# Relu scratch buffers for the layer sums kept on the scalar engine, with waits on the sum counters before reuse

A Trainium2 kernel in raw Bass, reviewed for correctness before it was run.

## The reference

~~~python
import numpy as np
import jax
import jax.numpy as jnp
def _softmax(x, axis=-1):
    return jax.nn.softmax(x, axis=axis)
def _gelu(x):
    return jax.nn.gelu(x, approximate=True)
def _silu(x):
    return jax.nn.silu(x)
def _sigmoid(x):
    return jax.nn.sigmoid(x)
def _layernorm(x, axis=-1, eps=1e-05):
    m = jnp.mean(x, axis=axis, keepdims=True)
    v = jnp.var(x, axis=axis, keepdims=True)
    return (x - m) / jnp.sqrt(v + eps)
def _scatter_add(tgt, idx, src, axis=0):
    return tgt.at[idx].add(src)
def _segment_sum(src, seg, n):
    return jax.ops.segment_sum(src, seg, n)
kernel_name = 'mk_dlrm_tower_d1_rec_r8_58edbe'
def setup_inputs(seed: int=0):
    np.random.seed(seed)
    _w = jnp.asarray
    def _rec_inputs():
        import jax
        import jax.numpy as jnp
        _tk = jax.random.key(seed)
        dense_ctx = jax.random.normal(jax.random.fold_in(_tk, 190), (1024, 16), jnp.float32)
        ids = jnp.stack([jax.random.randint(jax.random.fold_in(_tk, 200 + f), (1024,), 0, v, jnp.int32) for f, v in enumerate([1000, 1000, 1000, 1250, 12500, 125000, 125000, 1250, 1000, 1250, 1250, 125000, 1000, 1000, 12500, 125000, 12500, 125000, 125000, 12500, 1250, 1000, 125000, 1000, 1000, 12500, 1250, 1000, 12500, 1000, 1000, 1000])], axis=1)
        tbl_0 = 0.05 * jax.random.normal(jax.random.fold_in(_tk, 500 + 0), (1000, 16), jnp.float32)
        tbl_1 = 0.05 * jax.random.normal(jax.random.fold_in(_tk, 500 + 1), (1000, 16), jnp.float32)
        tbl_2 = 0.05 * jax.random.normal(jax.random.fold_in(_tk, 500 + 2), (1000, 16), jnp.float32)
        tbl_3 = 0.05 * jax.random.normal(jax.random.fold_in(_tk, 500 + 3), (1250, 16), jnp.float32)
        tbl_4 = 0.05 * jax.random.normal(jax.random.fold_in(_tk, 500 + 4), (12500, 16), jnp.float32)
        tbl_5 = 0.05 * jax.random.normal(jax.random.fold_in(_tk, 500 + 5), (125000, 16), jnp.float32)
        tbl_6 = 0.05 * jax.random.normal(jax.random.fold_in(_tk, 500 + 6), (125000, 16), jnp.float32)
        tbl_7 = 0.05 * jax.random.normal(jax.random.fold_in(_tk, 500 + 7), (1250, 16), jnp.float32)
        tbl_8 = 0.05 * jax.random.normal(jax.random.fold_in(_tk, 500 + 8), (1000, 16), jnp.float32)
        tbl_9 = 0.05 * jax.random.normal(jax.random.fold_in(_tk, 500 + 9), (1250, 16), jnp.float32)
        tbl_10 = 0.05 * jax.random.normal(jax.random.fold_in(_tk, 500 + 10), (1250, 16), jnp.float32)
        tbl_11 = 0.05 * jax.random.normal(jax.random.fold_in(_tk, 500 + 11), (125000, 16), jnp.float32)
        tbl_12 = 0.05 * jax.random.normal(jax.random.fold_in(_tk, 500 + 12), (1000, 16), jnp.float32)
        tbl_13 = 0.05 * jax.random.normal(jax.random.fold_in(_tk, 500 + 13), (1000, 16), jnp.float32)
        tbl_14 = 0.05 * jax.random.normal(jax.random.fold_in(_tk, 500 + 14), (12500, 16), jnp.float32)
        tbl_15 = 0.05 * jax.random.normal(jax.random.fold_in(_tk, 500 + 15), (125000, 16), jnp.float32)
        tbl_16 = 0.05 * jax.random.normal(jax.random.fold_in(_tk, 500 + 16), (12500, 16), jnp.float32)
        tbl_17 = 0.05 * jax.random.normal(jax.random.fold_in(_tk, 500 + 17), (125000, 16), jnp.float32)
        tbl_18 = 0.05 * jax.random.normal(jax.random.fold_in(_tk, 500 + 18), (125000, 16), jnp.float32)
        tbl_19 = 0.05 * jax.random.normal(jax.random.fold_in(_tk, 500 + 19), (12500, 16), jnp.float32)
        tbl_20 = 0.05 * jax.random.normal(jax.random.fold_in(_tk, 500 + 20), (1250, 16), jnp.float32)
        tbl_21 = 0.05 * jax.random.normal(jax.random.fold_in(_tk, 500 + 21), (1000, 16), jnp.float32)
        tbl_22 = 0.05 * jax.random.normal(jax.random.fold_in(_tk, 500 + 22), (125000, 16), jnp.float32)
        tbl_23 = 0.05 * jax.random.normal(jax.random.fold_in(_tk, 500 + 23), (1000, 16), jnp.float32)
        tbl_24 = 0.05 * jax.random.normal(jax.random.fold_in(_tk, 500 + 24), (1000, 16), jnp.float32)
        tbl_25 = 0.05 * jax.random.normal(jax.random.fold_in(_tk, 500 + 25), (12500, 16), jnp.float32)
        tbl_26 = 0.05 * jax.random.normal(jax.random.fold_in(_tk, 500 + 26), (1250, 16), jnp.float32)
        tbl_27 = 0.05 * jax.random.normal(jax.random.fold_in(_tk, 500 + 27), (1000, 16), jnp.float32)
        tbl_28 = 0.05 * jax.random.normal(jax.random.fold_in(_tk, 500 + 28), (12500, 16), jnp.float32)
        tbl_29 = 0.05 * jax.random.normal(jax.random.fold_in(_tk, 500 + 29), (1000, 16), jnp.float32)
        tbl_30 = 0.05 * jax.random.normal(jax.random.fold_in(_tk, 500 + 30), (1000, 16), jnp.float32)
        tbl_31 = 0.05 * jax.random.normal(jax.random.fold_in(_tk, 500 + 31), (1000, 16), jnp.float32)
        _rk = jax.random.fold_in(_tk, 7)
        W_top1 = 0.0693375 * jax.random.normal(jax.random.fold_in(_tk, 801), (208, 512), jnp.float32)
        W_top2 = 0.0441942 * jax.random.normal(jax.random.fold_in(_tk, 802), (512, 256), jnp.float32)
        W_top3 = 0.0625 * jax.random.normal(jax.random.fold_in(_tk, 803), (256, 1), jnp.float32)
        b_top1 = jnp.zeros((512,), jnp.float32)
        b_top2 = jnp.zeros((256,), jnp.float32)
        return (dense_ctx, ids, tbl_0, tbl_1, tbl_2, tbl_3, tbl_4, tbl_5, tbl_6, tbl_7, tbl_8, tbl_9, tbl_10, tbl_11, tbl_12, tbl_13, tbl_14, tbl_15, tbl_16, tbl_17, tbl_18, tbl_19, tbl_20, tbl_21, tbl_22, tbl_23, tbl_24, tbl_25, tbl_26, tbl_27, tbl_28, tbl_29, tbl_30, tbl_31, W_top1, b_top1, W_top2, b_top2, W_top3)
    dense_ctx, ids, tbl_0, tbl_1, tbl_2, tbl_3, tbl_4, tbl_5, tbl_6, tbl_7, tbl_8, tbl_9, tbl_10, tbl_11, tbl_12, tbl_13, tbl_14, tbl_15, tbl_16, tbl_17, tbl_18, tbl_19, tbl_20, tbl_21, tbl_22, tbl_23, tbl_24, tbl_25, tbl_26, tbl_27, tbl_28, tbl_29, tbl_30, tbl_31, W_top1, b_top1, W_top2, b_top2, W_top3 = _rec_inputs()
    def _L0_rec_setup():
        import jax, jax.numpy as jnp
        import numpy as np
        B, M, D = (2048, 32, 16)
        LAYERS = [64, 64, 64]
        key = jax.random.key(seed)
        ks = jax.random.split(key, 4)
        inp = {'embeddings': jax.random.normal(ks[0], (B, M, D), dtype=jnp.float32)}
        hk_1 = M
        for i, hk in enumerate(LAYERS):
            scale = (2.0 / (M * hk_1 + hk)) ** 0.5
            inp[f'W{i}'] = jax.random.normal(ks[i + 1], (M, hk_1, hk), dtype=jnp.float32) * scale
            hk_1 = hk
        return inp
    _L0_rec_all = _L0_rec_setup()
    _L0_rec_in = {k: v for k, v in _L0_rec_all.items() if k in ('W0', 'W1', 'W2')}
    del _L0_rec_all
    return {'dense_ctx': dense_ctx, 'ids': ids, 'tbl_0': tbl_0, 'tbl_1': tbl_1, 'tbl_2': tbl_2, 'tbl_3': tbl_3, 'tbl_4': tbl_4, 'tbl_5': tbl_5, 'tbl_6': tbl_6, 'tbl_7': tbl_7, 'tbl_8': tbl_8, 'tbl_9': tbl_9, 'tbl_10': tbl_10, 'tbl_11': tbl_11, 'tbl_12': tbl_12, 'tbl_13': tbl_13, 'tbl_14': tbl_14, 'tbl_15': tbl_15, 'tbl_16': tbl_16, 'tbl_17': tbl_17, 'tbl_18': tbl_18, 'tbl_19': tbl_19, 'tbl_20': tbl_20, 'tbl_21': tbl_21, 'tbl_22': tbl_22, 'tbl_23': tbl_23, 'tbl_24': tbl_24, 'tbl_25': tbl_25, 'tbl_26': tbl_26, 'tbl_27': tbl_27, 'tbl_28': tbl_28, 'tbl_29': tbl_29, 'tbl_30': tbl_30, 'tbl_31': tbl_31, 'W_top1': W_top1, 'b_top1': b_top1, 'W_top2': W_top2, 'b_top2': b_top2, 'W_top3': W_top3, 'L0_rec_W0': _L0_rec_in['W0'], 'L0_rec_W1': _L0_rec_in['W1'], 'L0_rec_W2': _L0_rec_in['W2']}
def reference(dense_ctx, ids, tbl_0, tbl_1, tbl_2, tbl_3, tbl_4, tbl_5, tbl_6, tbl_7, tbl_8, tbl_9, tbl_10, tbl_11, tbl_12, tbl_13, tbl_14, tbl_15, tbl_16, tbl_17, tbl_18, tbl_19, tbl_20, tbl_21, tbl_22, tbl_23, tbl_24, tbl_25, tbl_26, tbl_27, tbl_28, tbl_29, tbl_30, tbl_31, W_top1, b_top1, W_top2, b_top2, W_top3, L0_rec_W0, L0_rec_W1, L0_rec_W2):
    import jax
    import jax.numpy as jnp
    def _L0_rec_ref(embeddings, W0, W1, W2):
        import jax, jax.numpy as jnp
        import numpy as np
        B, M, D = (2048, 32, 16)
        LAYERS = [64, 64, 64]
        x0 = embeddings
        xk = x0
        outs = []
        for W in (W0, W1, W2):
            xk = jax.nn.relu(jnp.einsum('bmd,bhd,mhk->bkd', x0, xk, W))
            outs.append(jnp.sum(xk, axis=2))
        return jnp.concatenate(outs, axis=1)
    e = jnp.stack([tbl_0[ids[:, 0]], tbl_1[ids[:, 1]], tbl_2[ids[:, 2]], tbl_3[ids[:, 3]], tbl_4[ids[:, 4]], tbl_5[ids[:, 5]], tbl_6[ids[:, 6]], tbl_7[ids[:, 7]], tbl_8[ids[:, 8]], tbl_9[ids[:, 9]], tbl_10[ids[:, 10]], tbl_11[ids[:, 11]], tbl_12[ids[:, 12]], tbl_13[ids[:, 13]], tbl_14[ids[:, 14]], tbl_15[ids[:, 15]], tbl_16[ids[:, 16]], tbl_17[ids[:, 17]], tbl_18[ids[:, 18]], tbl_19[ids[:, 19]], tbl_20[ids[:, 20]], tbl_21[ids[:, 21]], tbl_22[ids[:, 22]], tbl_23[ids[:, 23]], tbl_24[ids[:, 24]], tbl_25[ids[:, 25]], tbl_26[ids[:, 26]], tbl_27[ids[:, 27]], tbl_28[ids[:, 28]], tbl_29[ids[:, 29]], tbl_30[ids[:, 30]], tbl_31[ids[:, 31]]], axis=1)
    z = _L0_rec_ref(e, L0_rec_W0, L0_rec_W1, L0_rec_W2)
    z = z.reshape(z.shape[0], -1)
    h = jnp.concatenate([z, dense_ctx], axis=1)
    h = jnp.maximum(h @ W_top1 + b_top1, 0.0)
    h = jnp.maximum(h @ W_top2 + b_top2, 0.0)
    y = h @ W_top3
    return y
_drawn_inputs = setup_inputs
def setup_inputs(seed=0):
    import zlib
    import numpy as np
    out = dict(_drawn_inputs(seed))
    spreads = {'b_top1': (0.0, 2.0), 'b_top2': (0.0, 0.8)}
    factors = {'tbl_0': 8.0,
     'tbl_1': 8.0,
     'tbl_2': 8.0,
     'tbl_3': 8.0,
     'tbl_4': 8.0,
     'tbl_5': 8.0,
     'tbl_6': 8.0,
     'tbl_7': 8.0,
     'tbl_8': 8.0,
     'tbl_9': 8.0,
     'tbl_10': 8.0,
     'tbl_11': 8.0,
     'tbl_12': 8.0,
     'tbl_13': 8.0,
     'tbl_14': 8.0,
     'tbl_15': 8.0,
     'tbl_16': 8.0,
     'tbl_17': 8.0,
     'tbl_18': 8.0,
     'tbl_19': 8.0,
     'tbl_20': 8.0,
     'tbl_21': 8.0,
     'tbl_22': 8.0,
     'tbl_23': 8.0,
     'tbl_24': 8.0,
     'tbl_25': 8.0,
     'tbl_26': 8.0,
     'tbl_27': 8.0,
     'tbl_28': 8.0,
     'tbl_29': 8.0,
     'tbl_30': 8.0,
     'tbl_31': 8.0,
     'L0_rec_W0': 3.628,
     'L0_rec_W1': 8.0,
     'L0_rec_W2': 8.0,
     'dense_ctx': 7.79}
    for name, (base, spread) in spreads.items():
        noise = np.random.default_rng([zlib.crc32(name.encode()), seed]).standard_normal(out[name].shape)
        drawn = base * np.exp(spread * noise) if base else spread * noise
        out[name] = jnp.asarray(drawn.astype(out[name].dtype))
    for name, factor in factors.items():
        out[name] = (out[name] * factor).astype(out[name].dtype)
    return out
~~~

## The kernel before

This version failed with a data race:

~~~text
RaceCondition: Single-core race (core 0)
WRITE(relu_one) without proper synchronization with prior op WRITE(relu_one) which is Activation instruction #19, but this WRITE is only synchronized with Activation instructions through #12.
Prior Instruction I-2144 : ACT Activation out=[dt.float32@relu_one_set:[[16, 128], [1, 16]], dt.float32@z_set:[[1536, 128], [1, 1]]] in=[dt.float32@acc0_set:[[512, 128], [64, 4], [1, 4]], 0, 1, 0] func=ActivationFunctionType.Relu 
Current Instruction I-2145 : ACT Activation out=[dt.float32@relu_one_set:[[16, 128], [1, 16]], dt.float32@z_set+1:[[1536, 128], [1, 1]]] in=[dt.float32@acc0_set+4:[[512, 128], [64, 4], [1, 4]], 0, 1, 0] func=ActivationFunctionType.Relu 
~~~

~~~python
import concourse.bass as bass
from concourse import mybir
from contextlib import ExitStack
B, M, D, K = 1024, 32, 16, 64
P = 128
S = 64
N = S * D
BLK = N // 2
T = M * K // P
G = 4
GROUPS = T // G
J = 8
ROWS = 2 * M + 11
RING = 12
BUFFERS = 6
H1, H2 = 512, 256
HALVES = 2
UNITS = HALVES + (B - HALVES * S // 2) // S
LAST = UNITS - 1
COLS = B // 2
STEP = 4
RUN = P // STEP
BASE_ROW = M - 1
POOL_SLOTS = 4
EARLY = 2
AHEAD = 7
def half(u):
    return u < HALVES
def width(u):
    return N // 2 if half(u) else N
def fields(u):
    return J if half(u) else 2 * J
def z_at(u):
    return u * S // 4 if half(u) else (u - HALVES // 2) * S // 2
def samples(u):
    return width(u) // (2 * D)
def pool_tiles(layer, u):
    return () if (layer, u) in ((2, 0), (3, 0), (2, 1)) else (5, 6, 7)
def steps_of(layer, u):
    if layer == 1:
        return ((0, 1), (1, 1), (2, 1), (3, 1)) if u == 0 else ((0, 4),)
    second = 1 if pool_tiles(layer, u) else 4
    if layer == 2:
        return (0, 2), (2, 2), (4, second), (8, 4), (12, 2), (14, 2)
    return (0, 4), (4, second), (8, 4), (12, 2), (14, 2)
def order_of(layer, u):
    if not pool_tiles(layer, u):
        return [("step", i) for i in range(len(steps_of(layer, u)))]
    if layer == 2:
        return [("step", 0), ("step", 1), ("pool", 0), ("step", 2), ("pool", 1), ("pool", 2),
                ("step", 3), ("step", 4), ("step", 5)]
    return [("step", 0), ("step", 1), ("pool", 0), ("pool", 1), ("step", 2), ("pool", 2), ("step", 3),
            ("step", 4)]
CUT = 2
CUT_ORDER = ([("step", 0), ("step", 1), ("pool", 0), ("pool", 1), ("pool", 2)], [("step", 2), ("step", 3), ("step", 4)])
def sequence():
    def every(layer, u):
        return [(layer, u, i) for i in range(len(steps_of(layer, u)))]
    yield from every(1, 0)
    for u in range(LAST):
        yield from every(2, u)
        yield from every(1, u + 1)
        if u + 1 < LAST:
            yield from every(3, u)
    yield from every(3, LAST - 1)[:CUT]
    yield from every(2, LAST)
    yield from every(3, LAST - 1)[CUT:]
    yield from every(3, LAST)
def places():
    out, owner, at, made = {}, [0] * RING, 0, 0
    for number, (layer, u, i) in enumerate(sequence()):
        count = steps_of(layer, u)[i][1]
        if at + count > RING:
            at = 0
        out[layer, u, i] = number, at, max(owner[at:at + count]), made + count
        for k in range(count):
            made += 1
            owner[at + k] = made
        at += count
    return out
def pool_places():
    order = [(layer, u) for u in range(LAST - 1) for layer in (2, 3)]
    order += [(2, LAST - 1), (3, LAST - 1), (2, LAST), (3, LAST)]
    tiles = [(layer, u, i) for layer, u in order for i in range(len(pool_tiles(layer, u)))]
    return {tile: k for k, tile in enumerate(tiles)}
def banks():
    order = [(1, 0)]
    for u in range(LAST):
        order += [(2, u), (1, u + 1), (3, u)]
    order += [(2, LAST), (3, LAST)]
    out, had = {}, {}
    for n, stage in enumerate(order):
        bank = out[2, LAST][0] if stage == (3, LAST) else n % 2
        out[stage] = bank, had.get(bank)
        had[bank] = stage
    return out
PLACES, POOL_PLACES, BANKS = places(), pool_places(), banks()
def made(layer, u, i=-1):
    return PLACES[layer, u, i % len(steps_of(layer, u))][0] + 1
def pool_units(layer, u):
    return sum(1 for v in range(u + 1) if pool_tiles(layer, v))
def used(layer, u):
    return PLACES[layer, u, len(steps_of(layer, u)) - 1][3]
def build(nc, ids0, ids, table, dense_t, w1a, w1b, wsq, w2, w3, wt1, bt1, wt2, bt2, wt3, out):
    fp32, i32 = mybir.dt.float32, mybir.dt.int32
    ALU = mybir.AluOpType
    ACT = mybir.ActivationFunctionType
    with ExitStack() as ctx:
        def sb(name, shape, dt=fp32):
            return ctx.enter_context(nc.sbuf_tensor(name, shape, dt))
        def ps(name, shape):
            return ctx.enter_context(nc.psum_tensor(name, shape, fp32))
        def sem(name):
            return ctx.enter_context(nc.semaphore(name))
        scratch_half = nc.dram_tensor("x0_scratch_half", (HALVES, ROWS, N // 2), fp32, kind="Internal").ap()
        scratch_full = nc.dram_tensor("x0_scratch", (UNITS - HALVES, ROWS, N), fp32, kind="Internal").ap()
        ids0_sb = sb("ids0_sb", [P, 2, J], i32)
        ids_sb = sb("ids_sb", [P, M - 1, J], i32)
        rows = [sb(f"rows{i}", [P, 2 * J * D]) for i in range(2)]
        xt = [sb(f"xt{i}", [P, S * D // 4]) for i in range(2)]
        spread = sb("spread", [P, BUFFERS, G * N])
        first = sb("first", [P, N])
        prod = sb("prod", [P, RING, N])
        prod_pool = sb("prod_pool", [P, POOL_SLOTS, N])
        square = sb("square", [M, N])
        x1_pool = sb("x1_pool", [P, N])
        x2_pool = sb("x2_pool", [P, N])
        relu_one = sb("relu_one", [P, D])
        relu_2 = sb("relu_2", [P, BLK])
        relu_last = sb("relu_last", [P, BLK])
        z = sb("z", [P, 3, COLS])
        w_1 = sb("w_1", [P, G, K])
        w_1b = sb("w_1b", [P, G, K])
        w_sq = sb("w_sq", [M, K])
        w_2 = sb("w_2", [P, T, K])
        w_3 = sb("w_3", [P, T, K])
        b_1 = sb("b_1", [P, H1 // P])
        b_2 = sb("b_2", [P, H2 // P])
        w_top3 = sb("w_top3", [P, H2 // P])
        warm = sb("warm", [1, 1])
        free = (GROUPS * LAST + GROUPS) % BUFFERS
        assert free + 2 <= BUFFERS
        old = [spread[:, free:free + 2, :].rearrange("p g n -> p (g n)"),
               prod[:, :, :].rearrange("p t n -> p (t n)")]
        at = [0, 0]
        def room(i, n):
            at[i] += n
            assert at[i] <= (2 * G * N, RING * N)[i]
            return old[i][:, at[i] - n:at[i]]
        w_top1 = room(0, 3 * H1).rearrange("p (l n) -> p l n", n=H1)
        w_dense = room(0, H1)
        dense = room(0, BLK)
        w_top2 = room(0, H1 // P * H2).rearrange("p (s n) -> p s n", n=H2)
        h_1 = room(1, H1 // P * 2 * BLK).rearrange("p (s g n) -> p s g n", g=2, n=BLK)
        h_2 = room(1, H2 // P * 2 * BLK).rearrange("p (s g n) -> p s g n", g=2, n=BLK)
        y = room(1, 2 * BLK)[0:1, :].rearrange("p (g n) -> p g n", n=BLK)
        acc = [ps(f"acc{i}", [P, BLK]) for i in range(2)]
        x1 = ps("x1", [P, N])
        x2 = ps("x2", [P, N])
        x0 = ps("x0", [P, N])
        ids0_in, ids_in, consts_in, tower_in = sem("ids0_in"), sem("ids_in"), sem("consts_in"), sem("tower_in")
        weights_in, small_in = sem("weights_in"), sem("small_in")
        idx_ready, w1_folded = sem("idx_ready"), sem("w1_folded")
        gathered = [sem(f"gathered{i}") for i in range(2)]
        turned = sem("turned")
        scratch_in = [sem(f"scratch_in{i}") for i in range(2)]
        first_in = sem("first_in")
        tile_in = [sem(f"tile_in{t}") for t in range(G)]
        spread_in = [sem(f"spread_in{i}") for i in range(BUFFERS)]
        x0_ready = sem("x0_ready")
        prod_ready, prod_free = sem("prod_ready"), sem("prod_free")
        pool_ready, pool_free = sem("pool_ready"), sem("pool_free")
        square_ready, square_free = sem("square_ready"), sem("square_free")
        x_ready = [sem(f"x{l + 1}_ready") for l in range(2)]
        x_pool_ready = [sem(f"x{l + 1}_pool_ready") for l in range(2)]
        relu_2_ready, relu_last_ready = sem("relu_2_ready"), sem("relu_last_ready")
        summed = [sem(f"summed{l}") for l in range(3)]
        h1_mm, h1_out, h2_mm, h2_out = sem("h1_mm"), sem("h1_out"), sem("h2_mm"), sem("h2_out")
        y_mm, y_out, stored = sem("y_mm"), sem("y_out"), sem("stored")
        def gathers_done(u):
            return 16 * sum(fields(v) for v in range(u % 2, u + 1, 2))
        def stores_done(u):
            return 32 * (u // 2 + 1)
        def tiles(u, t, n):
            q = GROUPS * u + t // G
            assert t % G + n <= G
            w = width(u)
            return spread[:, q % BUFFERS, t % G * w:(t % G + n) * w].rearrange("p (t n) -> p t n", n=w)
        def scratch(u, row, column=0):
            return scratch_half[u, row, column] if half(u) else scratch_full[u - HALVES, row, column]
        def loaded(u, t):
            if u == 0 and t < G:
                return tile_in[t], 16
            q = GROUPS * u + t // G
            return spread_in[q % BUFFERS], 16 * (q // BUFFERS + (q % BUFFERS > 0))
        def x2_of(u):
            return x0 if u == LAST else x2
        def x2_pool_of(u):
            return x1_pool if u == LAST else x2_pool
        def store(engine, u):
            n = width(u) // 4
            to = scratch(u, 0)
            to = bass.AP(tensor=to.tensor, offset=to.offset, ap=[[n, P], [M * 4 * n, 2], [1, n]])
            src = xt[u % 2][:, 0:n].rearrange("p (a n) -> p a n", a=1)
            engine.dma_start(to, src.to_broadcast([P, 2, n])).then_inc(scratch_in[u % 2], 16)
        def store_wrapped(engine, u):
            n = width(u) // 4
            to = scratch(u, 2 * M)
            to = bass.AP(tensor=to.tensor, offset=to.offset, ap=[[n, 4 * (ROWS - 2 * M)], [1, n]])
            engine.dma_start(to, xt[u % 2][0:4 * (ROWS - 2 * M), 0:n]).then_inc(scratch_in[u % 2], 16)
        def side(x, blk):
            return x.rearrange("p (c g n) -> p g c n", c=4, g=2)[:, blk, :, :]
        def parts(x):
            return x.rearrange("p (c n) -> p c n", c=4)
        def to_h1(t, g):
            return (x1, x0, x2)[t][:, g * BLK:(g + 1) * BLK] if t < 3 else acc[g][:, :]
        def to_h2(t, g):
            return (x1, x0)[g][:, t * BLK:(t + 1) * BLK]
        def to_y(g):
            return x2[0:1, g * BLK:(g + 1) * BLK]
        block = ctx.enter_context(nc.Block())
        @block.sync
        def _(sp):
            def load_first(u):
                sp.wait_ge(scratch_in[u % 2], stores_done(u))
                if u:
                    sp.wait_ge(x0_ready, u)
                n = width(u)
                src = scratch(u, BASE_ROW)
                src = bass.AP(tensor=src.tensor, offset=src.offset, ap=[[n, RUN], [4 * n, STEP], [1, n]])
                sp.dma_start(first[:, 0:n], src).then_inc(first_in, 16)
            def load(u, t, count, landed):
                src, n = scratch(u, t), width(u)
                src = bass.AP(tensor=src.tensor, offset=src.offset, ap=[[n, RUN], [8 * n, STEP], [1, count * n]])
                sp.dma_start(tiles(u, t, count).rearrange("p t n -> p (t n)"), src).then_inc(landed, 16)
            def load_group(u, g):
                sp.wait_ge(scratch_in[u % 2], stores_done(u))
                load(u, G * g, G, loaded(u, G * g)[0])
            sp.dma_start(ids0_sb[:, :, :], ids0).then_inc(ids0_in, 16)
            sp.dma_start(ids_sb[:, :, :], ids).then_inc(ids_in, 16)
            sp.wait_ge(turned, 1)
            store(sp, 0)
            load_first(0)
            for t in range(G):
                load(0, t, 1, tile_in[t])
            sp.wait_ge(tile_in[1], 16)
            for g in range(1, GROUPS):
                load_group(0, g)
            for u in range(LAST):
                load_first(u + 1)
                if u >= 1:
                    sp.wait_ge(prod_ready, made(3, u - 1, 2))
                load_group(u + 1, 0)
                if u >= 1:
                    sp.wait_ge(prod_ready, made(3, u - 1, 3))
                load_group(u + 1, 1)
                sp.wait_ge(prod_ready, made(3, u, 0))
                sp.wait_ge(square_ready, u + 1)
                load_group(u + 1, 2)
                sp.wait_ge(prod_ready, made(3, u, 1))
                if pool_tiles(3, u):
                    sp.wait_ge(pool_ready, POOL_PLACES[3, u, 2] + 1)
                load_group(u + 1, 3)
            sp.wait_ge(prod_ready, made(3, LAST - 1))
            for g in range(2):
                own = slice(64 * g, 64 * g + K)
                sp.dma_start(w_top1[own, :, :], wt1[0:3 * K, :].rearrange("(l k) n -> k l n", k=K)).then_inc(tower_in, 16)
                own = slice(64 * g, 64 * g + D)
                sp.dma_start(w_dense[own, :], wt1[3 * K:3 * K + D, :]).then_inc(tower_in, 16)
                sp.dma_start(dense[own, :], dense_t[g]).then_inc(tower_in, 16)
            sp.dma_start(w_top2[:, :, :], wt2.rearrange("(s p) n -> p s n", p=P)).then_inc(tower_in, 16)
            sp.wait_ge(y_out, 2)
            for g in range(2):
                sp.dma_start(out[S:B, :].rearrange("(u g b) o -> g o u b", g=2, b=S // 2)[g],
                             y[:, g, S // 2:COLS].rearrange("p (u b) -> p u b", b=S // 2)).then_inc(stored, 16)
                sp.dma_start(out[0:S, :].rearrange("(u g b) o -> g o u b", g=2, b=S // 4)[g],
                             y[:, g, 0:S // 2].rearrange("p (u b) -> p u b", b=S // 4)).then_inc(stored, 16)
            sp.wait_ge(stored, 64)
        @block.gpsimd
        def _(pool):
            def gather(u, part):
                if u >= UNITS:
                    return
                if part.start == 0 and u >= 2:
                    pool.wait_ge(turned, u - 1)
                for j in range(fields(u))[part]:
                    group = u if half(u) else HALVES + 2 * (u - HALVES) + j // J
                    index = ids_sb[:, group - 1, j % J:j % J + 1] if group else ids0_sb[:, 0, j:j + 1]
                    nc.gpsimd.indirect_dma_start(
                        rows[u % 2][:, j * D:(j + 1) * D], None, table,
                        bass.IndirectOffsetOnAxis(ap=index, axis=0)).then_inc(gathered[u % 2], 16)
            def products(u, layer):
                x = x1_pool if layer == 2 else x2_pool_of(u)
                if pool_tiles(layer, u):
                    pool.wait_ge(x_pool_ready[layer - 2], pool_units(layer, u))
                for i, t in enumerate(pool_tiles(layer, u)):
                    k = POOL_PLACES[layer, u, i]
                    pool.wait_ge(*loaded(u, t))
                    if k >= POOL_SLOTS:
                        pool.wait_ge(pool_free, k - POOL_SLOTS + 1)
                    nc.gpsimd.tensor_tensor(prod_pool[:, k % POOL_SLOTS, 0:width(u)], tiles(u, t, 1)[:, 0, :],
                                            x[:, 0:width(u)], ALU.mult).then_inc(pool_ready, 1)
            pool.wait_ge(idx_ready, 1)
            gather(0, slice(0, fields(0)))
            pool.wait_ge(idx_ready, 2)
            gather(1, slice(0, fields(1)))
            gather(2, slice(0, AHEAD))
            for u in range(LAST - 1):
                products(u, 2)
                gather(u + 2, slice(AHEAD, None))
                gather(u + 3, slice(0, EARLY))
                products(u, 3)
                gather(u + 3, slice(EARLY, AHEAD))
            products(LAST - 1, 2)
            products(LAST - 1, 3)
            products(LAST, 2)
            products(LAST, 3)
        @block.vector
        def _(dve):
            def turn(u):
                dve.wait_ge(gathered[u % 2], gathers_done(u))
                if u >= 2:
                    dve.wait_ge(scratch_in[u % 2], stores_done(u - 2))
                n = fields(u) * D
                nc.vector.transpose(xt[u % 2][:, 0:n].rearrange("p (g b e) -> p g e b", b=32, e=D // 4),
                                    rows[u % 2][:, 0:n].rearrange("p (g q e) -> p g e q", q=32, e=D // 4)).then_inc(turned, 1)
            def multiply(layer, u, i, x):
                t, count = steps_of(layer, u)[i]
                _, at, free, _ = PLACES[layer, u, i]
                if layer < 3:
                    dve.wait_ge(*loaded(u, t))
                if free:
                    dve.wait_ge(prod_free, free)
                n = width(u)
                nc.vector.tensor_tensor(
                    prod[:, at:at + count, 0:n], tiles(u, t, count),
                    x[:, 0:n].rearrange("p (a n) -> p a n", a=1).to_broadcast([P, count, n]),
                    ALU.mult).then_inc(prod_ready, 1)
            def layer_1(u):
                dve.wait_ge(x0_ready, u + 1)
                for i in range(len(steps_of(1, u))):
                    multiply(1, u, i, x0)
            def sum_d(u, layer, kept):
                n = width(u) // 2
                nc.vector.tensor_reduce(z[:, layer, z_at(u):z_at(u) + samples(u)],
                                        kept[:, 0:n].rearrange("p (c b e) -> p b c e", c=4, e=D // 4),
                                        axis=mybir.AxisListType.XY, op=ALU.add).then_inc(summed[layer], 1)
            def sum_2(u):
                dve.wait_ge(relu_2_ready, u + 1)
                sum_d(u, 1, relu_2)
            dve.wait_ge(ids0_in, 16)
            nc.vector.tensor_tensor(ids0_sb[:, 0, :], ids0_sb[:, 0, :], ids0_sb[:, 1, :], ALU.add).then_inc(idx_ready, 1)
            dve.wait_ge(ids_in, 16)
            nc.vector.tensor_tensor(ids_sb[:, :, :], ids_sb[:, :, :], ids0_sb[:, 1:2, :].to_broadcast([P, M - 1, J]),
                                    ALU.add).then_inc(idx_ready, 1)
            dve.wait_ge(consts_in, 48)
            nc.vector.tensor_tensor(w_1[:, :, :], w_1[:, :, :], w_1b[:, :, :], ALU.add).then_inc(w1_folded, 1)
            turn(0)
            layer_1(0)
            turn(1)
            for u in range(LAST):
                dve.wait_ge(x_ready[0], u + 1)
                for i in range(len(steps_of(2, u))):
                    multiply(2, u, i, x1)
                layer_1(u + 1)
                if 0 < u and u + 2 < UNITS:
                    turn(u + 2)
                dve.wait_ge(x_ready[1], u + 1)
                if u + 1 < LAST:
                    for i in range(len(steps_of(3, u))):
                        if i == 2 and u == 0:
                            turn(2)
                        multiply(3, u, i, x2)
                        if i == 2:
                            sum_2(u)
            for i in range(CUT):
                multiply(3, LAST - 1, i, x2)
            sum_2(LAST - 1)
            dve.wait_ge(x_ready[0], LAST + 1)
            for i in range(len(steps_of(2, LAST))):
                multiply(2, LAST, i, x1)
            for i in range(CUT, len(steps_of(3, LAST - 1))):
                multiply(3, LAST - 1, i, x2)
            dve.wait_ge(x_ready[1], LAST + 1)
            for i in range(len(steps_of(3, LAST))):
                multiply(3, LAST, i, x2_of(LAST))
                if i == 1:
                    sum_2(LAST)
            dve.wait_ge(relu_last_ready, 1)
            sum_d(LAST, 2, relu_last)
        @block.scalar
        def _(act):
            def spread_out(u, to, src):
                n = width(u) // 2
                for blk in range(2):
                    for copy in range(2):
                        last = nc.scalar.activation(side(to[K * copy:K * copy + K, 0:2 * n], blk),
                                                    parts(src[K * blk:K * blk + K, 0:n]), ACT.Relu)
                return last
            def sum_kept(u, layer, src):
                per_b = src[:, 0:width(u) // 2].rearrange("p (c b e) -> p b c e", c=4, e=D // 4)
                one = relu_one[:, :].rearrange("p (c e) -> p c e", c=4)
                for b in range(samples(u)):
                    last = nc.scalar.activation(one, per_b[:, b, :, :], ACT.Relu,
                                                accum_out=z[:, layer, z_at(u) + b:z_at(u) + b + 1])
                last.then_inc(summed[layer], 1)
            def base_tile(u):
                act.wait_ge(first_in, 16 * (u + 1))
                if u:
                    act.wait_ge(prod_ready, made(1, u - 1))
                nc.scalar.activation(x0[:, 0:width(u)], first[:, 0:width(u)], ACT.Copy).then_inc(x0_ready, 1)
            def squares(u):
                act.wait_ge(*loaded(u, 0))
                if u:
                    act.wait_ge(square_free, u)
                nc.scalar.activation(square[:, 0:width(u)], tiles(u, 0, 1)[0:M, 0, :],
                                     ACT.Square).then_inc(square_ready, 1)
            def stores(u):
                act.wait_ge(turned, u + 1)
                store(act, u)
                store_wrapped(act, u)
            def after_1(u):
                src = acc[BANKS[1, u][0]]
                act.wait_ge(square_free, u + 1)
                spread_out(u, x1, src).then_inc(x_ready[0], 1)
                if u < 2:
                    stores(u + 1)
                if pool_tiles(2, u):
                    spread_out(u, x1_pool, src).then_inc(x_pool_ready[0], 1)
                sum_kept(u, 0, src)
            def after_2(u):
                src = acc[BANKS[2, u][0]]
                act.wait_ge(prod_free, used(2, u))
                spread_out(u, x2_of(u), src).then_inc(x_ready[1], 1)
                if u == 0:
                    squares(1)
                if pool_tiles(3, u):
                    spread_out(u, x2_pool_of(u), src).then_inc(x_pool_ready[1], 1)
                if u:
                    act.wait_ge(summed[1], u)
                n = width(u) // 2
                nc.scalar.activation(relu_2[:, 0:n], src[:, 0:n], ACT.Relu).then_inc(relu_2_ready, 1)
                if 0 < u and u + 2 < UNITS:
                    stores(u + 2)
            def after_3(u):
                act.wait_ge(prod_free, used(3, u))
                src = acc[BANKS[3, u][0]]
                if u < LAST:
                    sum_kept(u, 2, src)
                else:
                    nc.scalar.activation(relu_last[:, :], src[:, :], ACT.Relu).then_inc(relu_last_ready, 1)
            act.dma_start(w_1[:, :, :], w1a).then_inc(consts_in, 16)
            act.dma_start(w_1b[:, :, :], w1b).then_inc(consts_in, 16)
            act.dma_start(w_sq[:, :], wsq).then_inc(consts_in, 16)
            act.dma_start(w_2[:, :, :], w2).then_inc(weights_in, 16)
            act.dma_start(w_3[:, :, :], w3).then_inc(weights_in, 16)
            act.dma_start(b_1[:, :], bt1.rearrange("(t p) -> p t", p=P), allow_slow_non_contiguous=True).then_inc(small_in, 16)
            act.dma_start(b_2[:, :], bt2.rearrange("(t p) -> p t", p=P), allow_slow_non_contiguous=True).then_inc(small_in, 16)
            act.dma_start(w_top3[:, :], wt3.rearrange("(t p) o -> p (t o)", p=P), allow_slow_non_contiguous=True).then_inc(small_in, 16)
            act.wait_ge(consts_in, 48)
            nc.scalar.activation(warm[:, :], w_sq[0:1, 0:1], ACT.Relu)
            act.wait_ge(turned, 1)
            store_wrapped(act, 0)
            base_tile(0)
            squares(0)
            after_1(0)
            for u in range(LAST):
                base_tile(u + 1)
                if u:
                    squares(u + 1)
                after_2(u)
                after_1(u + 1)
                if u + 1 < LAST:
                    after_3(u)
            after_2(LAST)
            after_3(LAST - 1)
            after_3(LAST)
            act.wait_ge(small_in, 48)
            for t in range(H1 // P):
                for g in range(2):
                    act.wait_ge(h1_mm, 2 * t + g + 1)
                    nc.scalar.activation(h_1[:, t, g, :], to_h1(t, g), ACT.Relu, bias=b_1[:, t:t + 1]).then_inc(h1_out, 1)
            for g in range(2):
                for t in range(H2 // P):
                    act.wait_ge(h2_mm, 2 * g + t + 1)
                    nc.scalar.activation(h_2[:, t, g, :], to_h2(t, g), ACT.Relu, bias=b_2[:, t:t + 1]).then_inc(h2_out, 1)
            for g in range(2):
                act.wait_ge(y_mm, g + 1)
                nc.scalar.activation(y[:, g, :], to_y(g), ACT.Copy).then_inc(y_out, 1)
        @block.tensor
        def _(pe):
            def contract(u, to, w, moving, start, stop):
                n = width(u) // 2
                for blk in range(2):
                    last = nc.tensor.matmul(parts(to[K * blk:K * blk + K, 0:n]), w, side(moving[:, 0:2 * n], blk),
                                            start=start, stop=stop)
                return last
            def bank_of(layer, u):
                bank, before = BANKS[layer, u]
                if before:
                    pe.wait_ge((summed[0], relu_2_ready, summed[2])[before[0] - 1], before[1] + 1)
                return acc[bank]
            def layer_1(u):
                to = bank_of(1, u)
                for i, (t, count) in enumerate(steps_of(1, u)):
                    pe.wait_ge(prod_ready, made(1, u, i))
                    at = PLACES[1, u, i][1]
                    for k in range(count):
                        contract(u, to, w_1[:, t + k, :], prod[:, at + k, :], t + k == 0, False).then_inc(prod_free, 1)
                pe.wait_ge(square_ready, u + 1)
                contract(u, to, w_sq[:, :], square[:, :], False, True).then_inc(square_free, 1)
            def layer(u, number, order, done=0):
                w = (w_2, w_3)[number - 2]
                to = acc[BANKS[number, u][0]] if done else bank_of(number, u)
                for kind, i in order:
                    if kind == "pool":
                        k = POOL_PLACES[number, u, i]
                        pe.wait_ge(pool_ready, k + 1)
                        contract(u, to, w[:, pool_tiles(number, u)[i], :], prod_pool[:, k % POOL_SLOTS, :], False,
                                 False).then_inc(pool_free, 1)
                        done += 1
                    else:
                        pe.wait_ge(prod_ready, made(number, u, i))
                        t, count = steps_of(number, u)[i]
                        at = PLACES[number, u, i][1]
                        for k in range(count):
                            done += 1
                            contract(u, to, w[:, t + k, :], prod[:, at + k, :], done == 1,
                                     done == T).then_inc(prod_free, 1)
                return done
            pe.wait_ge(consts_in, 48)
            pe.wait_ge(w1_folded, 1)
            layer_1(0)
            pe.wait_ge(weights_in, 32)
            for u in range(LAST):
                layer(u, 2, order_of(2, u))
                layer_1(u + 1)
                if u + 1 < LAST:
                    layer(u, 3, order_of(3, u))
            done = layer(LAST - 1, 3, CUT_ORDER[0])
            layer(LAST, 2, order_of(2, LAST))
            layer(LAST - 1, 3, CUT_ORDER[1], done)
            layer(LAST, 3, order_of(3, LAST))
            pe.wait_ge(tower_in, 112)
            for l in range(3):
                pe.wait_ge(summed[l], UNITS)
            for t in range(H1 // P):
                for l in range(3):
                    for g in range(2):
                        own = slice(64 * g, 64 * g + K)
                        nc.tensor.matmul(to_h1(t, g), w_top1[own, l, t * P:(t + 1) * P], z[own, l, :],
                                         start=l == 0, stop=False)
                for g in range(2):
                    own = slice(64 * g, 64 * g + D)
                    nc.tensor.matmul(to_h1(t, g), w_dense[own, t * P:(t + 1) * P], dense[own, :],
                                     start=False, stop=True).then_inc(h1_mm, 1)
            pe.wait_ge(small_in, 48)
            for g in range(2):
                pe.wait_ge(h1_out, 2 * (H1 // P - 1) + g + 1)
                for t in range(H2 // P):
                    for s in range(H1 // P):
                        last = nc.tensor.matmul(to_h2(t, g), w_top2[:, s, t * P:(t + 1) * P], h_1[:, s, g, :],
                                                start=s == 0, stop=s == H1 // P - 1)
                    last.then_inc(h2_mm, 1)
            for g in range(2):
                for s in range(H2 // P):
                    pe.wait_ge(h2_out, 2 * g + s + 1)
                    last = nc.tensor.matmul(to_y(g), w_top3[:, s:s + 1], h_2[:, s, g, :],
                                            start=s == 0, stop=s == H2 // P - 1)
                last.then_inc(y_mm, 1)
def kernel(**inputs):
    import numpy as np
    import concourse.bacc as bacc
    from concourse.bass_utils import run_bass_kernel_spmd
    nc = bacc.Bacc("TRN2", target_bir_lowering=False, num_devices=1)
    arrays = {}
    def give(name, a):
        arrays[name] = np.ascontiguousarray(a)
        return nc.dram_tensor(name, arrays[name].shape, mybir.dt.from_np(arrays[name].dtype),
                              kind="ExternalInput").ap()
    tables = [np.asarray(inputs[f"tbl_{i}"]) for i in range(M)]
    starts = np.cumsum([0] + [len(t) for t in tables[:-1]]).astype(np.int32)
    ids = np.asarray(inputs["ids"])
    turns = ids.reshape(M, S // 2, 4, J).transpose(2, 1, 0, 3).reshape(P, M, J)
    offsets = np.repeat(starts.reshape(4, 1, J), S // 2, axis=1).reshape(P, 1, J)
    dense = np.asarray(inputs["dense_ctx"]).T
    halves = dense[:, 0:S].reshape(D, HALVES, 2, S // 4).transpose(2, 0, 1, 3).reshape(2, D, S // 2)
    rest = dense[:, S:].reshape(D, -1, 2, S // 2).transpose(2, 0, 1, 3).reshape(2, D, COLS - S // 2)
    dense_t = np.concatenate([halves, rest], axis=2)
    w0, w1, w2 = (np.asarray(inputs[f"L0_rec_W{i}"]) for i in range(3))
    p = np.arange(P)
    i, r = p // STEP, p % STEP
    field = (i[:, None] + 8 * r[:, None] + np.arange(T)) % M
    other = ((i + 4 * r - 1) % M)[:, None] + np.zeros(G, np.int64)
    mine = field[:, 0:G]
    twice = (mine - other) % M == M // 2
    w1b = w0[other, mine]
    w1b[twice] = 0.0
    args = [give("ids0", np.concatenate([turns[:, 0:1], offsets], axis=1)),
            give("ids_rest", turns[:, 1:]),
            give("table", np.concatenate(tables)), give("dense_t", dense_t),
            give("w1a", w0[mine, other]), give("w1b", w1b), give("wsq", w0[field[0:M, 0], field[0:M, 0]]),
            give("w2", w1[field, (p % K)[:, None]]), give("w3", w2[field, (p % K)[:, None]]),
            give("wt1", inputs["W_top1"]), give("bt1", inputs["b_top1"]),
            give("wt2", inputs["W_top2"]), give("bt2", inputs["b_top2"]),
            give("wt3", inputs["W_top3"])]
    out = nc.dram_tensor("y_out_dram", (B, 1), mybir.dt.float32, kind="ExternalOutput").ap()
    build(nc, *args, out)
    r = run_bass_kernel_spmd(nc, [arrays], core_ids=[0])
    return r.results[0]["y_out_dram"]
~~~

## The change

The scalar engine sums relu(acc) over D for layers 1 and 3, one activation with `accum_out` per sample. The version before threw every elementwise result into one shared `relu_one`, so consecutive activations wrote the same bytes with nothing ordering them. This version gives each layer a full-width scratch buffer `relu_out[layer]` and each sample its own 16-column slice. Before a buffer is written again, the scalar engine waits until `summed[layer]` shows that the previous unit is finished.

~~~diff
--- before.py
+++ after.py
@@ -124,11 +124,9 @@
         prod_pool = sb("prod_pool", [P, POOL_SLOTS, N])
         square = sb("square", [M, N])
         x1_pool = sb("x1_pool", [P, N])
         x2_pool = sb("x2_pool", [P, N])
-        relu_one = sb("relu_one", [P, D])
-        relu_2 = sb("relu_2", [P, BLK])
-        relu_last = sb("relu_last", [P, BLK])
+        relu_out = [sb(f"relu_out{i}", [P, BLK]) for i in range(3)]
         z = sb("z", [P, 3, COLS])
         w_1 = sb("w_1", [P, G, K])
         w_1b = sb("w_1b", [P, G, K])
         w_sq = sb("w_sq", [M, K])
@@ -346,9 +344,9 @@
                                         kept[:, 0:n].rearrange("p (c b e) -> p b c e", c=4, e=D // 4),
                                         axis=mybir.AxisListType.XY, op=ALU.add).then_inc(summed[layer], 1)
             def sum_2(u):
                 dve.wait_ge(relu_2_ready, u + 1)
-                sum_d(u, 1, relu_2)
+                sum_d(u, 1, relu_out[1])
             dve.wait_ge(ids0_in, 16)
             nc.vector.tensor_tensor(ids0_sb[:, 0, :], ids0_sb[:, 0, :], ids0_sb[:, 1, :], ALU.add).then_inc(idx_ready, 1)
             dve.wait_ge(ids_in, 16)
             nc.vector.tensor_tensor(ids_sb[:, :, :], ids_sb[:, :, :], ids0_sb[:, 1:2, :].to_broadcast([P, M - 1, J]),
@@ -386,9 +384,9 @@
                 multiply(3, LAST, i, x2_of(LAST))
                 if i == 1:
                     sum_2(LAST)
             dve.wait_ge(relu_last_ready, 1)
-            sum_d(LAST, 2, relu_last)
+            sum_d(LAST, 2, relu_out[2])
         @block.scalar
         def _(act):
             def spread_out(u, to, src):
                 n = width(u) // 2
@@ -397,12 +395,15 @@
                         last = nc.scalar.activation(side(to[K * copy:K * copy + K, 0:2 * n], blk),
                                                     parts(src[K * blk:K * blk + K, 0:n]), ACT.Relu)
                 return last
             def sum_kept(u, layer, src):
-                per_b = src[:, 0:width(u) // 2].rearrange("p (c b e) -> p b c e", c=4, e=D // 4)
-                one = relu_one[:, :].rearrange("p (c e) -> p c e", c=4)
+                if u:
+                    act.wait_ge(summed[layer], u)
+                n = width(u) // 2
+                per_b = src[:, 0:n].rearrange("p (c b e) -> p b c e", c=4, e=D // 4)
+                to = relu_out[layer][:, 0:n].rearrange("p (b c e) -> p b c e", c=4, e=D // 4)
                 for b in range(samples(u)):
-                    last = nc.scalar.activation(one, per_b[:, b, :, :], ACT.Relu,
+                    last = nc.scalar.activation(to[:, b, :, :], per_b[:, b, :, :], ACT.Relu,
                                                 accum_out=z[:, layer, z_at(u) + b:z_at(u) + b + 1])
                 last.then_inc(summed[layer], 1)
             def base_tile(u):
                 act.wait_ge(first_in, 16 * (u + 1))
@@ -438,18 +439,19 @@
                     spread_out(u, x2_pool_of(u), src).then_inc(x_pool_ready[1], 1)
                 if u:
                     act.wait_ge(summed[1], u)
                 n = width(u) // 2
-                nc.scalar.activation(relu_2[:, 0:n], src[:, 0:n], ACT.Relu).then_inc(relu_2_ready, 1)
+                nc.scalar.activation(relu_out[1][:, 0:n], src[:, 0:n], ACT.Relu).then_inc(relu_2_ready, 1)
                 if 0 < u and u + 2 < UNITS:
                     stores(u + 2)
             def after_3(u):
                 act.wait_ge(prod_free, used(3, u))
                 src = acc[BANKS[3, u][0]]
                 if u < LAST:
                     sum_kept(u, 2, src)
                 else:
-                    nc.scalar.activation(relu_last[:, :], src[:, :], ACT.Relu).then_inc(relu_last_ready, 1)
+                    act.wait_ge(summed[2], LAST)
+                    nc.scalar.activation(relu_out[2][:, :], src[:, :], ACT.Relu).then_inc(relu_last_ready, 1)
             act.dma_start(w_1[:, :, :], w1a).then_inc(consts_in, 16)
             act.dma_start(w_1b[:, :, :], w1b).then_inc(consts_in, 16)
             act.dma_start(w_sq[:, :], wsq).then_inc(consts_in, 16)
             act.dma_start(w_2[:, :, :], w2).then_inc(weights_in, 16)
~~~

## The check

The check is the build for the chip, then a run in the instruction-level simulator with its race detector on. The run must end, and the outputs must be finite and agree with the reference within bounds. The ways it can end:

A. it passes
B. a data race: two accesses to the same memory (SBUF, PSUM or DRAM) that nothing orders, a PSUM bank conflict among them
C. a semaphore race: a wait that different increments can meet, or an increment or clear that is not ordered with a wait and can change what the wait sees
D. deadlock or hang: instructions wait on each other for ever, whether the build finds the cycle, the simulator stops, or the run times out
E. NaN or inf turns up in an output or on the way
F. wrong values: finite, but they differ from the reference by more than the check allows
G. a read of memory that was never written or still holds another tile's data, or an access out of bounds
H. the build refuses the kernel: no space, an operand or instruction that the hardware rules do not allow, or a check of the builder such as low-precision accumulation
I. the chip stops the program with an error

## The review, before the run

**The changed code.** `to[:, b, :, :]` is columns 16b to 16b+15, for 16 samples in a half unit and 32 in a full one, so the writes within one trip are disjoint. The `accum_out` columns of `z` are also disjoint: `z_at` gives 0, 16, 32, 64, … 480, which covers 512.

Across trips, `act.wait_ge(summed[layer], u)` needs u increments. For layers 0 and 2 these come from the last activation of units 0 to u-1, all earlier on ACT, so there is no self-deadlock.

At the end, `act.wait_ge(summed[2], LAST)` needs 16. `sum_kept` for units 0 to 15 supplies exactly 16 before the full-width relu overwrites `relu_out[2]`. DVE then adds the 17th, behind `relu_last_ready`. `relu_out[1]` keeps its old guard. The reported race is closed.

**Space.** `relu_out` takes 6144 bytes per partition, about 2 KB more than before. `spread` is 98304, `prod` 49152 and `prod_pool` 16384, and the total is about 208,200 bytes. The Trainium skill's SBUF page gives about 208 KiB (212,992) usable, so it fits. PSUM uses 2 + 6 = 8 banks.

**Accumulator banks.** (1,u+1) follows (3,u-1) behind `summed[2] >= u`. (2,u+1) follows (1,u+1) behind `summed[0] >= u+2`. (3,u) follows (2,u) behind `relu_2_ready`. (3,16) reuses the bank of (2,16) behind `relu_2_ready >= 17`. The tower waits for 17 on all three counters. Safe.

**x0, x1, x2 and the pool copies.** `square_free` and `prod_free` reach ACT through PE, after DVE and Pool have read. x0 and `x1_pool` are reused at LAST only after `used(2, LAST)`. Safe.

**Rings, gathers, scratch.** PE consumes `prod` and `prod_pool` in the order of `sequence()` and `pool_places()`, the cut included. `turned`, `gathered` and `scratch_in` counts match. DRAM scratch is separate per unit. No wait cycle found.

**Spread buffers.** Slot q % 6 is refilled by q + 6. For u >= 1:
- `load_group(u + 1, 0)` replaces group 2 of unit u-1 (tiles 8–11) after `made(3, u - 1, 2)`, which is step (8,4). Correct.
- `load_group(u + 1, 1)` has q = 4u+5 and replaces 4u-1, group 3 of unit u-1 (tiles 12–15). It waits only for `made(3, u - 1, 3)`.
- Groups 2 and 3 replace groups 0 and 1 of unit u, guarded by steps 0 and 1, `square_ready` and `pool_ready`. Correct.

The second item deserves the least trust. Layer 3 has five steps, `(0, 4), (4, second), (8, 4), (12, 2), (14, 2)`. Index 3 is (12,2), and index 4 still reads tiles 14 and 15 from the same slot. `made` returns that step's number plus one, so the wait passes before step 4 has finished.

First case, u = 1: unit 2 group 1 is q = 9, slot 3. Unit 0 group 3 is q = 3, also slot 3, with tiles 14–15 at columns 1024–2047. The DMA writes columns 0–4095.

Nothing else known to SP covers step 4:
- - `load_first(u + 1)` waits for `x0_ready >= u+1`, from `base_tile(u)`, which knows no product of (3, u-1).
- `scratch_in` carries `turn(u+1)`, which DVE runs before (3,u-1), or before step 2 when u = 1.
- Tile 14's multiply does not delay the DMA.

So a DMA write to `spread` and a DVE read are unordered. The detector has already rejected a pair on one in-order engine, so this pair should not escape. The earlier failure came at ACT instruction 20, long before this load, so it vouches for nothing here.

**Numerics.** fp32 throughout. The `(c b e)` view matches `sum_d`, and `accum_out` sums 16 relu values as the reduce would. No uninitialised reads found; the highest scratch row read is 74 of 75.

Chances: A 0.22, B 0.65, C 0.02, D 0.03, E 0.01, F 0.03, G 0.01, H 0.03, I 0.00.

Forecast: B

## The result

The version failed with a data race.

~~~text
RaceCondition: Single-core race (core 0)
WRITE(spread) without proper synchronization with prior op READ(spread) which is DVE instruction #23, but this WRITE is only synchronized with DVE instructions through #22. The current op is SDMA packets on HWDGE queue of SP (qSPDynamicHW) engines 0,1,2,3,4,5,6,7,8,9,10,11,12,13,14,15 (#18 on engine 0).
Prior Instruction I-1501 : DVE TensorTensor wait:S[prod_free]>=28 out=[dt.float32@prod_set+2048:[[12288, 128], [1024, 2], [1, 512]]] in=[dt.float32@spread_set+13312:[[24576, 128], [1, 1024]], dt.float32@x2_set:[[1024, 128], [0, 2], [1, 512]]] op=AluOpType.mult  update:S[prod_ready]++1
Current Instruction I-91 :  SP DMACopy wait:S[scratch_in0]>=64 out=[dt.float32@spread_set+12288:[[24576, 128], [1, 1], [1, 4096]]] in=[dt.float32@x0_scratch_set+4096:[[1024, 32], [8192, 4], [1, 4096]]] queue=qSPDynamicHW mode=Copy oob_is_err=True cce_op=AluOpType.bypass single_packet=False ant_dge_precooked=False  update:S[spread_in3]+=16
~~~

## The repair

A later version passed the same check. Against the failing version:

~~~diff
--- before.py
+++ after.py
@@ -250,7 +250,7 @@
                     sp.wait_ge(prod_ready, made(3, u - 1, 2))
                 load_group(u + 1, 0)
                 if u >= 1:
-                    sp.wait_ge(prod_ready, made(3, u - 1, 3))
+                    sp.wait_ge(prod_ready, made(3, u - 1))
                 load_group(u + 1, 1)
                 sp.wait_ge(prod_ready, made(3, u, 0))
                 sp.wait_ge(square_ready, u + 1)
~~~

## Why

**The fault.** SP refills a `spread` slot while DVE may still be reading its last two tiles. The lines are in the SP loop and were not touched by the change:

`sp.wait_ge(prod_ready, made(3, u - 1, 3))`
`load_group(u + 1, 1)`

Layer 3 has five steps, `(0, 4), (4, second), (8, 4), (12, 2), (14, 2)`. Index 3 covers tiles 12 and 13, and index 4 covers 14 and 15. All four tiles belong to group 3 and share one slot. The wait ends when index 3 is done, with index 4 still to read.

**Identifying the pair.** The current instruction writes `spread_set+12288`, which is 3 × 4096, so slot 3. It reads `x0_scratch_set+4096`, which is row 4 of the first full unit (u = 2). It waits for `scratch_in0` at 64, which is `stores_done(2)`, and updates `spread_in3`. This is `load_group(2, 1)` in the trip u = 1, with q = 9 and 9 % 6 = 3.

The prior instruction reads `spread_set+13312`, which is 12288 + 1024. At half-unit width 512 that is the third tile of slot 3, and the run of 1024 covers two tiles. Slot 3 held q = 3, which is unit 0 group 3, so the tiles are 14 and 15. The other operand is `x2`, so this is layer 3 of unit 0, step index 4. The output `prod_set+2048` and the wait `S[prod_free]>=28` agree with `places()`, which gives this step ring position 2 and a former owner of 28.

**The numbers.** In `sequence()`, unit 0 layer 1 takes numbers 0 to 3, unit 0 layer 2 takes 4 to 9, unit 1 layer 1 takes 10, and unit 0 layer 3 takes 11 to 15. So `made(3, 0, 3)` is 15 and the last step needs 16.

Counting DVE instructions from 1:
- three adds, then `turn(0)`, four multiplies and `turn(1)` reach #9
- layer 2 is #10 to #15, and layer 1 of unit 1 is #16
- layer 3 steps 0 and 1 are #17 and #18, `turn(2)` is #19, step 2 is #20 and `sum_2(0)` is #21
- step 3 is #22 and step 4 is #23

`prod_ready` reaches 15 at #22. That is exactly the message: a read by #23, and synchronization only through #22.

**Why it appeared now.** The earlier version stopped first, on the `relu_one` pair. The edit to `relu_out` removed that stop and let the run reach the older fault.

**The repair.** `made(3, u - 1)` uses the default `i=-1`. With five steps, `-1 % 5` is 4, so the wait becomes 16 for u = 1 and names the last step in every trip from u = 1 on, where the wait stands. The refill can then start only after the last DVE read of the slot has finished. The pool tiles 5, 6 and 7 lie in group 1, so no Pool read of group 3 is involved. This cures the ordering and does not merely silence the check.

It is the only line that differs from the failing version, and the version with it passed. The `relu_out` buffers and the `summed` waits are in both versions, so they did not cause this failure. The passing run shows that the check accepts the kernel with them.

**What is not settled.** Only the u = 1 pair was reported. By reading, the later trips have the same gap, but none of them was run past this stop. Whether values would have come out wrong, and what the later load costs in time, is not shown.

## On a chip

It could do harm: the DMA queues and VectorE run independently, so unit 2's rows could replace tiles 14 and 15 of unit 0 during the multiply and give wrong sums without an error. The Trainium skill's DMA page ("DMA: Bandwidth & Descriptors") puts the first byte of a DMA issued from SP at about 0.6 µs, and its VectorE page ("VectorE: DVE Perf Modes") gives an fp32 two-tensor operation (N+151)/0.96 ns, about 1.2 µs for these 1024 elements, so an overlap is plausible. This rests on those pages and the code; it was not run on a chip.

## The review in hindsight

The review chose B and named the right place. The deciding step was to set each refill against the slot it replaces, and to find that "Index 3 is (12,2), and index 4 still reads tiles 14 and 15 from the same slot."

It then worked the first trip that has this wait, u = 1, with q = 9 on slot 3 over unit 0's group 3. The tool reported that same pair. It also searched for any other order that SP might have through `x0_ready` and `scratch_in`, and found none, which turned a suspicion into a forecast.

It was also right not to take the earlier failure as evidence for the rest of the kernel. That run stopped before this load, so it had tested nothing there. The review's finding that the `relu_one` race was closed, with the space and count checks around it, agrees with the repaired version passing.

It did not work out the semaphore values 15 and 16. That would have shown the gap as a number, but the conclusion did not depend on it.

## What to carry to other kernels

When a buffer slot is refilled, list every step that reads any part of it and check that the waits cover the last one on each engine that reads it; an index into a list of steps is easily one short when two steps share a slot. A checker that stops at its first race says nothing about code that runs later, so after a first race is fixed, read the unchanged waits again. Work out the semaphore value of the wait and of the last reader as numbers and compare them.
